# A change to a kernel

A Trainium2 kernel in raw Bass. Each change is traced through the code before it is run; then its result is given, and at the end why.

## The reference

~~~python
import numpy as np
import jax
import jax.numpy as jnp
def _softmax(x, axis=-1):
    return jax.nn.softmax(x, axis=axis)
def _gelu(x):
    return jax.nn.gelu(x, approximate=True)
def _silu(x):
    return jax.nn.silu(x)
def _sigmoid(x):
    return jax.nn.sigmoid(x)
def _layernorm(x, axis=-1, eps=1e-05):
    m = jnp.mean(x, axis=axis, keepdims=True)
    v = jnp.var(x, axis=axis, keepdims=True)
    return (x - m) / jnp.sqrt(v + eps)
def _scatter_add(tgt, idx, src, axis=0):
    return tgt.at[idx].add(src)
def _segment_sum(src, seg, n):
    return jax.ops.segment_sum(src, seg, n)
kernel_name = 'mk_decoder_preln_d1_seqx_r4_526f86'
def setup_inputs(seed: int=0):
    np.random.seed(seed)
    _w = jnp.asarray
    def _rec_inputs():
        import jax
        import jax.numpy as jnp
        _rk = jax.random.key(seed)
        x = 7.22e-05 + 1 * jax.random.normal(jax.random.fold_in(_rk, 1), (4, 512, 512), jnp.float32)
        _lenS = 512 - jax.random.randint(jax.random.fold_in(_rk, 7), (4,), 0, max(1, 512 // 4) + 1, jnp.int32)
        _lenS2 = 512 - jax.random.randint(jax.random.fold_in(_rk, 8), (4,), 0, max(1, 512 // 4) + 1, jnp.int32)
        _ctx_2048P = jax.random.normal(jax.random.fold_in(_rk, 11), (4, 16, 512), jnp.float32)
        _ctx_2048c = jax.random.dirichlet(jax.random.fold_in(_rk, 511), 0.3 * jnp.ones((16,), jnp.float32), (4, 512))
        _ctx_2048t = jnp.einsum('bsk,bkd->bsd', _ctx_2048c, _ctx_2048P)
        _ctx_2048t = _ctx_2048t * jax.lax.rsqrt(jnp.mean(jnp.square(_ctx_2048t)) + 1e-12) * 0.953939
        ctx_2048 = 4.13588e-05 + 0.999923 * (_ctx_2048t + 0.3 * jax.random.normal(jax.random.fold_in(_rk, 611), (4, 512, 512), jnp.float32))
        return (x, ctx_2048)
    x, ctx_2048 = _rec_inputs()
    def _L0_attn_setup():
        import jax, jax.numpy as jnp
        import numpy as np
        B, S, D = (2, 512, 512)
        H, G = (32, 8)
        GS = H // G
        HD = D // H
        key = jax.random.key(seed)
        ks = jax.random.split(key, 5)
        x = jax.random.normal(ks[0], (B, S, D), dtype=jnp.float32)
        Wq = jax.random.normal(ks[1], (D, D), dtype=jnp.float32) * 0.02
        Wk = jax.random.normal(ks[2], (G * HD, D), dtype=jnp.float32) * 0.02
        Wv = jax.random.normal(ks[3], (G * HD, D), dtype=jnp.float32) * 0.02
        Wo = jax.random.normal(ks[4], (D, D), dtype=jnp.float32) * 0.02
        return {'x': x, 'Wq': Wq, 'Wk': Wk, 'Wv': Wv, 'Wo': Wo}
    _L0_attn_all = _L0_attn_setup()
    _L0_attn_in = {k: v for k, v in _L0_attn_all.items() if k in ('Wq', 'Wk', 'Wv', 'Wo')}
    del _L0_attn_all
    def _L0_xattn_setup():
        import jax, jax.numpy as jnp
        import numpy as np
        N_HEAD = 8
        key = jax.random.key(seed)
        k1, k2, k3 = jax.random.split(key, 3)
        b, d, m = (4, 256, 512)
        c, n = (256, 512)
        q = jax.random.normal(k1, (b, d, m), dtype=jnp.float32)
        k = jax.random.normal(k2, (d // d * b, d, n), dtype=jnp.float32).reshape(b, d, n)
        v = jax.random.normal(k3, (b, c, n), dtype=jnp.float32)
        return {'q': q, 'k': k, 'v': v}
    _L0_xattn_all = _L0_xattn_setup()
    _L0_xattn_in = {k: v for k, v in _L0_xattn_all.items() if k in ()}
    del _L0_xattn_all
    def _L0_ffn_setup():
        import jax, jax.numpy as jnp
        import numpy as np
        EPS = 1e-05
        def _quant_weight(w):
            scale = jnp.mean(jnp.abs(w)) + EPS
            wq = jnp.clip(jnp.round(w / scale), -1.0, 1.0)
            return (wq, scale)
        def _quant_act(x):
            s = jnp.max(jnp.abs(x), axis=-1, keepdims=True) / 127.0 + EPS
            xq = jnp.clip(jnp.round(x / s), -128.0, 127.0)
            return (xq, s)
        def _qlinear(x, w):
            wq, ws = _quant_weight(w)
            xq, xs = _quant_act(x)
            y = jnp.einsum('bsi,oi->bso', xq, wq)
            return y * xs * ws
        key = jax.random.key(seed)
        k1, k2, k3, k4 = jax.random.split(key, 4)
        H, I = (512, 2048)
        x = jax.random.normal(k1, (4, 1024, H), dtype=jnp.float32)
        w_gate = jax.random.normal(k2, (I, H), dtype=jnp.float32) * (1.0 / np.sqrt(H))
        w_up = jax.random.normal(k3, (I, H), dtype=jnp.float32) * (1.0 / np.sqrt(H))
        w_down = jax.random.normal(k4, (H, I), dtype=jnp.float32) * (1.0 / np.sqrt(I))
        return {'x': x, 'w_gate': w_gate, 'w_up': w_up, 'w_down': w_down}
    _L0_ffn_all = _L0_ffn_setup()
    _L0_ffn_in = {k: v for k, v in _L0_ffn_all.items() if k in ('w_gate', 'w_up', 'w_down')}
    del _L0_ffn_all
    return {'x': x, 'ctx_2048': ctx_2048, 'L0_attn_Wq': _L0_attn_in['Wq'], 'L0_attn_Wk': _L0_attn_in['Wk'], 'L0_attn_Wv': _L0_attn_in['Wv'], 'L0_attn_Wo': _L0_attn_in['Wo'], 'L0_ffn_w_gate': _L0_ffn_in['w_gate'], 'L0_ffn_w_up': _L0_ffn_in['w_up'], 'L0_ffn_w_down': _L0_ffn_in['w_down']}
def reference(x, ctx_2048, L0_attn_Wq, L0_attn_Wk, L0_attn_Wv, L0_attn_Wo, L0_ffn_w_gate, L0_ffn_w_up, L0_ffn_w_down):
    import jax
    import jax.numpy as jnp
    def _L0_attn_ref(x, Wq, Wk, Wv, Wo):
        import jax, jax.numpy as jnp
        import numpy as np
        B, S, D = (2, 512, 512)
        H, G = (32, 8)
        GS = H // G
        HD = D // H
        b, s, _ = x.shape
        q = (x @ Wq.T).reshape(b, s, G, GS, HD)
        k = (x @ Wk.T).reshape(b, s, G, HD)
        v = (x @ Wv.T).reshape(b, s, G, HD)
        scores = jnp.einsum('bqgjd,bkgd->bgjqk', q, k) / np.sqrt(HD).astype(np.float32)
        qpos = jnp.arange(s)
        mask = qpos[:, None] < qpos[None, :]
        scores = jnp.where(mask, -jnp.inf, scores)
        w = jax.nn.softmax(scores, axis=-1)
        ctx = jnp.einsum('bgjqk,bkgd->bqgjd', w, v).reshape(b, s, D)
        return ctx @ Wo.T
    def _L0_xattn_ref(q, k, v):
        import jax, jax.numpy as jnp
        import numpy as np
        N_HEAD = 8
        b, d, m = q.shape
        c = v.shape[1]
        h = N_HEAD
        qh = q.reshape(b * h, d // h, m)
        kh = k.reshape(b * h, d // h, -1)
        vh = v.reshape(b * h, c // h, -1)
        scale = 1.0 / jnp.sqrt(jnp.asarray(d // h, dtype=q.dtype))
        qk = jnp.einsum('bdm,bdn->bmn', qh, kh) * scale
        sm = jax.nn.softmax(qk, axis=-1)
        ret = jnp.einsum('bmn,bcn->bcm', sm, vh)
        return ret.reshape(b, c, m)
    def _L0_ffn_ref(x, w_gate, w_up, w_down):
        import jax, jax.numpy as jnp
        import numpy as np
        EPS = 1e-05
        def _quant_weight(w):
            scale = jnp.mean(jnp.abs(w)) + EPS
            wq = jnp.clip(jnp.round(w / scale), -1.0, 1.0)
            return (wq, scale)
        def _quant_act(x):
            s = jnp.max(jnp.abs(x), axis=-1, keepdims=True) / 127.0 + EPS
            xq = jnp.clip(jnp.round(x / s), -128.0, 127.0)
            return (xq, s)
        def _qlinear(x, w):
            wq, ws = _quant_weight(w)
            xq, xs = _quant_act(x)
            y = jnp.einsum('bsi,oi->bso', xq, wq)
            return y * xs * ws
        gate = jax.nn.silu(_qlinear(x, w_gate))
        up = _qlinear(x, w_up)
        return _qlinear(gate * up, w_down)
    x = x + _L0_attn_ref(_layernorm(x, axis=-1), L0_attn_Wq, L0_attn_Wk, L0_attn_Wv, L0_attn_Wo)
    x = x + _L0_xattn_ref(_layernorm(x, axis=-1), ctx_2048, ctx_2048)
    x = x + _L0_ffn_ref(_layernorm(x, axis=-1), L0_ffn_w_gate, L0_ffn_w_up, L0_ffn_w_down)
    return x
_drawn_inputs = setup_inputs
def setup_inputs(seed=0):
    import zlib
    import numpy as np
    out = dict(_drawn_inputs(seed))
    spreads = {}
    factors = {'L0_attn_Wq': 8.0, 'L0_attn_Wk': 7.743}
    for name, (base, spread) in spreads.items():
        noise = np.random.default_rng([zlib.crc32(name.encode()), seed]).standard_normal(out[name].shape)
        drawn = base * np.exp(spread * noise) if base else spread * noise
        out[name] = jnp.asarray(drawn.astype(out[name].dtype))
    for name, factor in factors.items():
        out[name] = (out[name] * factor).astype(out[name].dtype)
    return out
~~~

## The kernel

This version passes the check below. Parts that the changes do not touch are left out, as marked.

~~~python
import numpy as np
import concourse.bass as bass
from concourse import mybir
from contextlib import ExitStack
F32 = mybir.dt.float32
F32R = mybir.dt.float32r
BF16 = mybir.dt.bfloat16
ALU = mybir.AluOpType
ACT = mybir.ActivationFunctionType
AX = mybir.AxisListType
P = 128
BATCH, SEQ, DIM = 4, 512, 512
TOKENS = BATCH * SEQ
TILES = TOKENS // P
TPB = SEQ // P
KD = DIM // P
HEADS, GROUPS, HDIM = 32, 8, 16
GSZ = HEADS // GROUPS
XHEADS, XROWS = 8, 64
FF = 2048
KF = FF // P
LN_EPS = 1e-5
Q_EPS = 1e-5
MAGIC = 12582912.0
NEG = -1e30
LOWEST = -3e38
STACK = 96
# ... lines 28 to 39 left out
class Store:
    def __init__(self, nc, ctx, phase, sems_ctx):
        self.nc, self.ctx, self.phase, self.sems_ctx = nc, ctx, phase, sems_ctx
    def sb(self, name, shape, dt=F32):
        return self.ctx.enter_context(self.nc.sbuf_tensor(f"{self.phase}_{name}", shape, dt))
    def ps(self, name, shape, dt=F32):
        return self.ctx.enter_context(self.nc.psum_tensor(f"{self.phase}_{name}", shape, dt))
    def sem(self, name):
        return self.sems_ctx.enter_context(self.nc.semaphore(f"{self.phase}_{name}"))
    def sems(self, name, n=UNROLL):
        return [self.sem(f"{name}{k}") for k in range(n)]
class Steps:
    COUNT = BATCH * GROUPS
    LAST = COUNT + 5
    BLOCKS = GSZ * TPB
    STACK_LOADS = 6
    HEADROWS = GSZ * HDIM
    OUT, TURN = "out", "turn"
    EARLY_STEPS, EARLY_BANKS, BANKS = 2, 2, 4
    RING, RAW = 5, 6
    def __init__(self):
        units = []
        for j in range(0, GSZ, 2):
            units += [((j, 0, 0), (j, 2, P)), ((j, 3, 0),), ((j, 1, 0), (j + 1, 1, 2 * P)), ((j + 1, 0, 0), (j + 1, 2, P)), ((j + 1, 3, 0),)]
        self.units, self.nu = units, len(units)
        self.order = [0, 1, self.OUT, 2, self.TURN] + list(range(3, self.nu))
        self.use = {}
        for i in range(self.LAST):
            for k in self.order:
                if 0 <= i - (4 if k == self.OUT else 1 if k == self.TURN else 0) < self.COUNT:
                    self.use[i, k] = len(self.use)
        self.early = [key for key in self.use if key[0] < self.EARLY_STEPS]
    def bank(self, keep, i, k):
        u = self.use[i, k]
        return keep["p1_early"][u % self.EARLY_BANKS] if u < len(self.early) else keep["p1"][(u - len(self.early)) % self.BANKS]
    def holder(self, i, k):
        u = self.use[i, k]
# ... lines 77 to 82 left out
def first_scores(nc, pe, st, keep, i, k):
# ... lines 84 to 89 left out
    for j, qt, c in st.units[k]:
        w = (qt + 1) * P
        last = nc.tensor.matmul(st.bank(keep, i, k)[:, c:c + w], keep["qs"][0:STACK, s, j, qt * P:(qt + 1) * P], keep["ks"][0:STACK, s, 0:w],
                                start=True, stop=True)
    last.then_inc(keep["p1_full"], 1)
def turn_maxima(nc, pe, st, keep, i):
    if 0 <= i - 1 < st.COUNT:
        pe.wait_ge(keep["p1_used"], st.use[i - 1, st.nu - 1] + 1)
        bank_free(pe, st, keep, i, st.TURN)
        nc.tensor.transpose(st.bank(keep, i, st.TURN)[0:st.BLOCKS, 0:P], keep["mx"][:, (i - 1) % 2, :], keep["ident"][:]).then_inc(keep["p1_full"], 1)
def keep_maxima(nc, dve, st, keep, i, k, junk):
    bank = st.bank(keep, i, k)
    slots = junk.shape[1] // 2
    dve.wait_ge(keep["p1_full"], st.use[i, k] + 1)
    for n, (j, qt, c) in enumerate(st.units[k]):
        w, col = (qt + 1) * P, TPB * j + qt
        dve.sem_inc(keep["dve_passed"], 1)
        best = nc.vector.tensor_tensor_reduce(out=junk[:, 2 * (st.use[i, k] % slots) + n, 0:w], in0=bank[:, c:c + w],
                                              in1=keep["mask_qk"][:, SEQ - w:], scale=1.0, scalar=LOWEST,
                                              op0=ALU.add, op1=ALU.max, accum_out=keep["mx"][:, i % 2, col:col + 1])
    best.then_inc(keep["p1_used"], 1)
def split_maxima(nc, dve, st, keep, i):
    j = i - 1
    maxima = st.bank(keep, i, st.TURN)[0:st.BLOCKS, 0:P]
    mrow = keep["mrow"]
    dve.wait_ge(keep["p1_full"], st.use[i, st.TURN] + 1)
# ... lines 116 to 119 left out
    nc.vector.scalar_tensor_tensor(out=mrow[:, j % st.RING, 1, :], in0=maxima, scalar=-1.0, in1=mrow[:, j % st.RING, 0, :],
                                   op0=ALU.mult, op1=ALU.subtract).then_inc(keep["p1_used"], 1)
def load_stacks(sp, st, scr, keep, i):
    b, g, s = i // GROUPS, i % GROUPS, i % st.RING
    qs, ks = keep["qs"], keep["ks"]
    for t in (g * st.HEADROWS // P, DIM // P):
        if b == BATCH - 1 and t == DIM // P - 1:
# ... lines 127 to 130 left out
    for qpart, count in ((0, 3), (1, 2), (2, 1)):
        rows = slice(first * HDIM, (first + count) * HDIM)
        src = scr["qp"][qpart, bass.ds(DIM * b + st.HEADROWS * g, st.HEADROWS), :].rearrange("(r j) c -> r (j c)", r=HDIM)
        sp.dma_start(qs[rows, s, :, :].rearrange("p j c -> p (j c)"),
                     src.unsqueeze(1).broadcast_to([HDIM, count, GSZ * SEQ])).then_inc(keep["stacks_in"][s], 16)
        sp.dma_start(ks[rows, s, :], scr["kp"][0:count, bass.ds(P * b + HDIM * g, HDIM), :]
                     .rearrange("s r c -> r s c")).then_inc(keep["stacks_in"][s], 16)
        first += count
def load_maxima(sp, st, keep, j):
    sp.wait_ge(keep["p1_used"], st.use[j + 1, st.TURN] + 1)
    for part in range(2):
        sp.dma_start(keep["qs"][STACK + part:STACK + part + 1, j % st.RING, :, :].rearrange("p j c -> p (j c)"),
                     keep["mrow"][:, j % st.RING, part, :]).then_inc(keep["m_in"][j % st.RING], 16)
def place_attention(nc, ctx, keep, st):
    at = {}
    def here(name, shape, dt=F32):
        at[name] = -(-nc.sbuf_base // 32) * 32
        keep[name] = ctx.enter_context(nc.sbuf_tensor(f"b_{name}", shape, dt))
    for name in ("wg", "tok"):
        at[name] = keep["at"][name]
    here("probs", [P, 2, GSZ * sum(SEQ - kb * P for kb in range(TPB))])
    here("junk", [P, 2 * st.BANKS, SEQ], BF16)
    here("osb", [P, 2, SEQ])
    here("wst", [P, st.RAW, 512])
    def over(name, shape, place, dt=F32):
        keep["a_" + name] = nc.alloc_sbuf_tensor_at(f"a_{name}", shape, dt, offset=place)
    KB = 1024
    over("parts", [P, DIM // P + 1, 3, SEQ], at["wg"], BF16)
    over("wst", [P, 3, FF], at["wg"] + 15 * KB)
    over("rest", [P, 2, SEQ], at["wg"] + 39 * KB)
    over("vts", [P, SEQ], at["wg"] + 43 * KB)
    W = DIM + 2 * P
    over("wraw", [P, KD, W], at["tok"])
    over("x", [P, TPB, DIM], at["tok"] + 12 * KB)
    over("absjunk", [P, 2, FF], at["tok"] + 20 * KB, BF16)
    over("junk", [P, 2 * st.EARLY_BANKS, SEQ], at["tok"] + 28 * KB, BF16)
    over("xhi", [P, 2, KD, SEQ], at["probs"], F32R)
    over("xlo", [P, 2, KD, SEQ], at["probs"] + 16 * KB, F32R)
    over("xn", [P, TPB, DIM], at["probs"] + 32 * KB)
    over("whi", [P, KD, W], at["junk"], F32R)
    over("wlo", [P, KD, W], at["wst"], F32R)
    bank = {n: ctx.enter_context(nc.psum_tensor(f"ab_{n}", [P, SEQ], F32)) for n in ("e0", "e1", "t0", "t1", "j0", "j1", "j2", "pv")}
# ... lines 173 to 176 left out
def attention(nc, io, scr, keep):
    st = Steps()
    with ExitStack() as ctx:
# ... lines 180 to 182 left out
        block = ctx.enter_context(nc.Block())
# ... lines 184 to 199 left out
        @block.tensor
# ... lines 201 to 203 left out
def project_qkv(nc, ctx, io, scr, keep, st):
# ... lines 205 to 207 left out
    W = DIM + 2 * P
# ... lines 209 to 211 left out
    PJ = 3
# ... lines 213 to 215 left out
    veps = m.sb("veps", [P, TPB]); veps_done = m.sem("veps_done")
    asum = m.sb("asum", [P, 3, BATCH]); tsum = m.sb("tsum", [P, 3])
# ... lines 218 to 224 left out
    x0_in, w_in = m.sems("x0_in", TPB), {t: m.sem(f"w_in_{t}") for t in ("wk", "wq", "wv")}
    wof_in = m.sem("wof_in")
    consts, ident_z = m.sem("consts"), m.sem("ident_z")
    ones_set = m.sem("ones_set")
    w_high = m.sem("w_high")
    w_split = m.sem("w_split")
    x_in, stat_done, aggr_done, rstd_done, normed = (m.sem(s) for s in ("x_in", "stat", "aggr", "rstd", "normed"))
    transposed, hi_done, lo_done = m.sem("transposed"), m.sem("hi_done"), m.sem("lo_done")
    projected, part_h, rest_done, part_m, part_l = (m.sem(s) for s in ("projected", "part_h", "rest_done", "part_m", "part_l"))
    parts_out = keep["parts_out"]
    v_projected, v_read, v_turned, v_kept = m.sem("v_projected"), m.sem("v_read"), m.sem("v_turned"), m.sem("v_kept")
    wst_in = m.sems("wst_in", 3)
    abs_done, total, scaled = m.sem("abs_done"), m.sem("total"), m.sem("scaled")
    wo_high, padded = m.sem("wo_high"), m.sem("padded")
    x_d = io["x"].rearrange("(b t p) c -> b p t c", b=BATCH, p=P)
# ... lines 240 to 248 left out
    def sync(sp):
# ... lines 250 to 270 left out
        for b in range(BATCH):
            more = b + 1 < BATCH
            if b + 2 < BATCH:
# ... lines 274 to 290 left out
            elif b == 2:
                sp.wait_ge(w_split, len(TILE_ORDER))
                sp.dma_start(wraw[:, :, 0:DIM], io["wo"].rearrange("(k p) n -> p k n", p=P)).then_inc(wof_in, 16)
                load_stacks(sp, st, scr, keep, 2)
                load_stacks(sp, st, scr, keep, 3)
            if more:
                store_parts(b, 4)
    def gpsimd(pool):
        nc.gpsimd.memset(keep["minus_half"][:], -0.5)
        nc.gpsimd.memset(keep["ident"][:], 0.0)
        nc.gpsimd.memset(keep["identb"][:], 0.0)
        nc.gpsimd.memset(keep["mask_qk"][:], 0.0)
        nc.gpsimd.memset(keep["mask_kq"][:], 0.0).then_inc(ident_z, 1)
        pool.wait_ge(ident_z, 1)
        for name in ("ident", "identb"):
            nc.gpsimd.affine_select(out=keep[name][:], in_=keep[name][:], compare_op=ALU.not_equal, fill=1.0,
                                    base=0, pattern=[[-1, P]], channel_multiplier=1)
        nc.gpsimd.affine_select(out=keep["mask_qk"][:, SEQ - P:], in_=keep["mask_qk"][:, SEQ - P:],
                                compare_op=ALU.is_ge, fill=NEG, base=0, pattern=[[-1, P]], channel_multiplier=1)
        nc.gpsimd.affine_select(out=keep["mask_kq"][:], in_=keep["mask_kq"][:], compare_op=ALU.is_ge, fill=NEG,
                                base=0, pattern=[[0, GSZ], [1, P]], channel_multiplier=-1).then_inc(consts, 1)
        def deviations(n, b, tiles):
            pool.wait_ge(aggr_done, TPB * b + tiles.stop)
            pool.sem_inc(keep["pool_passed"], 1)
            nc.gpsimd.tensor_scalar(veps[:, tiles], mv[:, tiles, 1], LN_EPS, None, ALU.add).then_inc(veps_done, 1)
            pool.wait_ge(veps_done, n + 1)
            if due(TPB * b):
                pool.wait_ge(normed, TPB * b)
            nc.gpsimd.tensor_tensor(rstd[:, tiles], veps[:, tiles], keep["minus_half"][:, tiles], ALU.pow).then_inc(rstd_done, 1)
        def part(g):
            b, n = divmod(g, NT)
            t = PARTED[n]
# ... lines 323 to 330 left out
            nc.gpsimd.tensor_tensor(parts[:, t, 2, :], rest[:, g % 2, :], parts[:, t, 1, :], ALU.subtract).then_inc(part_l, 1)
# ... lines 332 to 334 left out
        nc.gpsimd.memset(keep["v"][:, :, :, HDIM:2 * HDIM], 1.0).then_inc(padded, 1)
        pool.wait_ge(padded, 1)
        nc.gpsimd.memset(keep["ks"][STACK:P, :, :], 1.0).then_inc(padded, 1)
        pool.wait_ge(padded, 2)
        for b in range(BATCH):
            if b + 1 < BATCH:
# ... lines 341 to 343 left out
        t, g = PARTED[NT - 1], NT * BATCH - 1
        pool.wait_ge(part_l, g + 1)
        pool.wait_ge(part_h, g + 1)
        pool.dma_start(scr["qp"][:, bass.ds(DIM * (BATCH - 1) + P * t, P), :].rearrange("s r c -> r s c"),
                       parts[:, t, :, :]).then_inc(keep["last_out"], 16)
    def scalar(act):
# ... lines 350 to 372 left out
        def keep_v(b):
            act.wait_ge(v_turned, b + 1)
            nc.scalar.activation(keep["v"][:, GROUPS * b:GROUPS * (b + 1), :, 0:HDIM].rearrange("p g t d -> p t g d"),
                                 pv.rearrange("p t (g d) -> p t g d", d=HDIM), ACT.Copy).then_inc(v_kept, 1)
# ... lines 377 to 384 left out
        for b in range(BATCH):
            more = b + 1 < BATCH
# ... lines 387 to 402 left out
    def vector(dve):
# ... lines 404 to 411 left out
        def normalise(b, t):
            nc.vector.tensor_scalar(xn[:, t, :], x[:, t, :], mv[:, t, 0:1], rstd[:, t:t + 1], ALU.subtract,
                                    ALU.mult).then_inc(normed, 1)
        def split(b, t):
            dve.wait_ge(hi_done, TPB * b + t + 1)
            nc.vector.tensor_tensor(xlo[:, b % 2, :, columns(t)], turned(b, t), xhi[:, b % 2, :, columns(t)].bitcast(F32),
                                    ALU.subtract).then_inc(lo_done, 1)
        def split_weights(n):
            t = TILE_ORDER[n]
            dve.wait_ge(w_high, n + 1)
            nc.vector.tensor_tensor(wlo[:, :, columns(t)], wraw[:, :, columns(t)], whi[:, :, columns(t)].bitcast(F32),
                                    ALU.subtract).then_inc(w_split, 1)
        def remainder(b, n):
# ... lines 425 to 428 left out
            nc.vector.tensor_tensor(rest[:, g % 2, :], pj[g % PJ][:], parts[:, t, 0, :], ALU.subtract).then_inc(rest_done, 1)
# ... lines 430 to 453 left out
        dve.wait_ge(consts, 1)
        for b in range(BATCH):
# ... lines 456 to 488 left out
            if not more:
                dve.wait_ge(total, 1)
                nc.vector.reduce_sum(tsum[:], tr[0][:, 0, 0:3 * BATCH].rearrange("p (w b) -> p w b", w=3), AX.X).then_inc(scaled, 1)
# ... lines 492 to 497 left out
    def tensor(pe):
# ... lines 499 to 503 left out
        pe.wait_ge(consts, 1)
        def turn(b, t):
# ... lines 506 to 508 left out
            for k in range(KD):
                last = nc.tensor.transpose(turned(b, t)[:, k, :], xn[:, t, k * P:(k + 1) * P], keep["ident"][:])
            last.then_inc(transposed, 1)
        def turn_v(b):
            pe.wait_ge(v_read, b + 1)
            for t in range(TPB):
                last = nc.tensor.transpose(pv[:, t, :], vts[:, t * P:(t + 1) * P], keep["ident"][:])
            last.then_inc(v_turned, 1)
        def tile(b, idx):
# ... lines 518 to 520 left out
            if t == V_TILE:
                if b > 0:
                    pe.wait_ge(v_kept, b)
                bank = pv.rearrange("p t c -> p (t c)")
            else:
# ... lines 526 to 528 left out
                bank = pj[g % PJ][:]
            n = 0
            for k in range(KD):
                for wp, xp in ((whi, xhi), (whi, xlo), (wlo, xhi)):
                    last = nc.tensor.matmul(bank, wp[:, k, columns(t)], xp[:, b % 2, k, :], start=n == 0, stop=n == 3 * KD - 1)
                    n += 1
            last.then_inc(v_projected if t == V_TILE else projected, 1)
        def early(b, idx):
            for i, k in early_after(b, idx):
                if k == st.TURN:
                    turn_maxima(nc, pe, st, keep, i)
# ... lines 540 to 546 left out
        for b in range(BATCH):
            more = b + 1 < BATCH
# ... lines 549 to 566 left out
            if not more:
                pe.wait_ge(abs_done, 3 * BATCH)
                nc.tensor.matmul(tr[0][:, 0, 0:3 * BATCH], ones[:], asum[:].rearrange("p w b -> p (w b)"), start=True,
# ... lines 570 to 572 left out
    keep.update(padded=padded, rest_done=rest_done, part_l=part_l, lo_done=lo_done, scaled=scaled, v_kept=v_kept)
    return {"sync": sync, "gpsimd": gpsimd, "scalar": scalar, "vector": vector, "tensor": tensor}
def self_attention(nc, ctx, io, scr, keep, st):
    STEPS, LAST = st.COUNT, st.LAST
    BANKS2 = 3
    OUT, TURN = st.OUT, st.TURN
    HEADROWS = st.HEADROWS
    m = Store(nc, ctx, "b", keep["semaphores"])
    qs, ks, mx = keep["qs"], keep["ks"], keep["mx"]
    width = [SEQ - kb * P for kb in range(TPB)]
    at = [GSZ * sum(width[:kb]) for kb in range(TPB)]
    probs, junk, osb, wst = (keep[n] for n in ("probs", "junk", "osb", "wst"))
    rec = m.sb("rec", [P, 2, TPB, GSZ])
    tok = keep["tok"]
    PART, FETCH = 512, 3
    p2, pv = keep["p2"], keep["pv"]
    p1_full, p1_used, m_in = keep["p1_full"], keep["p1_used"], keep["m_in"]
    scores, exps = m.sem("scores"), m.sem("exps")
    weighted, osb_full = m.sem("weighted"), m.sem("osb_full")
    rec_done = m.sem("rec_done")
    wst_in, wq1, wq2 = m.sems("wst_in", FETCH), m.sem("wq1"), m.sem("wq2")
    EXPS = []
    for kb in range(TPB):
        EXPS.append((kb, 0, GSZ, 0, P))
        rest = width[kb] - P
        if rest:
            EXPS += [(kb, j, SEQ // rest, P, rest) for j in range(0, GSZ, SEQ // rest)]
    EXPS_OF = [sum(e[0] <= kb for e in EXPS) for kb in range(TPB)]
    NE = len(EXPS)
    def pblock(s, kb):
        return probs[:, s, at[kb]:at[kb] + GSZ * width[kb]].rearrange("p (j w) -> p j w", j=GSZ)
    def sync(sp):
        for i in range(st.EARLY_STEPS, LAST):
            j = i - 2
            if 0 < j < STEPS:
                load_maxima(sp, st, keep, j)
            n = i + 1
            if UNROLL <= n < STEPS:
                if due(n - st.RING + 1):
                    sp.wait_ge(scores, NE * (n - st.RING + 1))
                load_stacks(sp, st, scr, keep, n)
    def gpsimd(pool):
        weights = (("w_gate", keep["wg"]), ("w_up", keep["wu"]), ("w_down", keep["wd"]))
        PARTS = KD * FF // PART
        def load(t):
            if t >= 3 * PARTS:
                return
            if due(t - st.RAW + 1):
                pool.wait_ge(wq2, t - st.RAW + 1)
            pool.dma_start(wst[:, t % st.RAW, :], io[weights[t // PARTS][0]][:, bass.ds(PART * (t % PARTS), PART)]).then_inc(wst_in[t % FETCH], 16)
        def quantise(t):
            w, start = t // PARTS, PART * (t % PARTS)
            pool.wait_ge(wst_in[t % FETCH], 16 * (t // FETCH + 1))
            load(t + FETCH)
            raw = wst[:, t % st.RAW, :]
            out = weights[w][1][:].rearrange("p k n -> p (k n)")[:, start:start + PART]
            nc.gpsimd.tensor_scalar(raw, raw, keep["winv"][:, w:w + 1], MAGIC, ALU.mult, ALU.add).then_inc(wq1, 1)
            pool.wait_ge(wq1, t + 1)
            nc.gpsimd.tensor_scalar(out, raw, MAGIC, None, ALU.subtract).then_inc(wq2, 1)
            pool.wait_ge(wq2, t + 1)
            nc.gpsimd.tensor_scalar(out, out, 1.0, -1.0, ALU.min, ALU.max)
        NPARTS = BATCH * (DIM // P + 1)
        pool.wait_ge(keep["rest_done"], NPARTS)
        for t in range(FETCH):
            load(t)
        pool.wait_ge(keep["part_l"], NPARTS)
        for t, out in enumerate(keep["parts_out"]):
            pool.wait_ge(out, 16 * (BATCH - 1 if t == DIM // P - 1 else BATCH))
        pool.wait_ge(keep["last_out"], 16)
        pool.wait_ge(keep["scaled"], 3)
        for t in range(3 * PARTS):
            quantise(t)
    def scalar(act):
        for i in range(LAST):
            j, j3 = i - 2, i - 3
            def exponential(n):
                if not 0 <= j < STEPS:
                    return
                kb, j0, nj, c, w = EXPS[n]
                if n == 0 and due(j - 1):
                    act.wait_ge(weighted, j - 1)
                act.wait_ge(scores, NE * j + n + 1)
                nc.scalar.activation(pblock(j % 2, kb)[:, j0:j0 + nj, c:c + w],
                                     p2[(NE * j + n) % BANKS2][:, 0:nj * w].rearrange("p (j c) -> p j c", j=nj),
                                     ACT.Exp, scale=float(HDIM) ** -0.5).then_inc(exps, 1)
            for n in range(5):
                exponential(n)
            if 0 <= j3 < STEPS:
                act.wait_ge(weighted, j3 + 1)
                if due(j3 - 1):
                    act.wait_ge(p1_full, st.use[j3 + 2, OUT] + 1)
                nc.scalar.activation(osb[:, j3 % 2, :], pv[:], ACT.Copy).then_inc(osb_full, 1)
            for n in range(5, NE):
                exponential(n)
    def vector(dve):
        def keep_outputs(i):
            j = i - 4
            dve.wait_ge(p1_full, st.use[i, OUT] + 1)
            turned = st.bank(keep, i, OUT)[:].rearrange("p (t j d) -> p t j d", t=TPB, j=GSZ)
            nc.vector.reciprocal(rec[:, j % 2, :, :], turned[:, :, :, HDIM]).then_inc(rec_done, 1)
            dve.wait_ge(rec_done, j + 1)
            b, g = j // GROUPS, j % GROUPS
            nc.vector.tensor_tensor(tok[:, TPB * b:TPB * (b + 1), HEADROWS * g:HEADROWS * (g + 1)].rearrange("p t (j d) -> p t j d", j=GSZ),
                                    turned[:, :, :, 0:HDIM], rec[:, j % 2, :, :].unsqueeze(3).broadcast_to([P, TPB, GSZ, HDIM]),
                                    ALU.mult).then_inc(p1_used, 1)
        for i in range(st.EARLY_STEPS, LAST):
            for k in st.order:
                if (i, k) not in st.use:
                    continue
                if k == OUT:
                    keep_outputs(i)
                elif k == TURN:
# ... lines 685 to 687 left out
    def tensor(pe):
# ... lines 689 to 691 left out
        for i in range(st.EARLY_STEPS, LAST):
            j2, j3, j4 = i - 2, i - 3, i - 4
            def turn_outputs():
                if 0 <= j4 < STEPS:
                    pe.wait_ge(osb_full, j4 + 1)
                    bank_free(pe, st, keep, i, OUT)
                    for t in range(TPB):
                        last = nc.tensor.transpose(st.bank(keep, i, OUT)[:, t * P:(t + 1) * P], osb[:, j4 % 2, t * P:(t + 1) * P], keep["ident"][:])
                    last.then_inc(p1_full, 1)
            def second_scores(n):
                if not 0 <= j2 < STEPS:
                    return
                kb, j0, nj, c, w = EXPS[n]
                s, unit = j2 % st.RING, NE * j2 + n
                if n == 0:
                    pe.wait_ge(m_in[s], 32 * (j2 // st.RING + 1))
                if due(unit - BANKS2 + 1):
                    pe.wait_ge(exps, unit - BANKS2 + 1)
                else:
                    pe.wait_ge(keep["rest_done"], BATCH * (DIM // P + 1) - BANKS2 + unit + 1)
                bank = p2[unit % BANKS2][:, 0:nj * w]
                last = nc.tensor.matmul(bank, ks[0:STACK + 2, s, kb * P:(kb + 1) * P],
                                        qs[0:STACK + 2, s, j0:j0 + nj, kb * P + c:kb * P + c + w], start=True, stop=c > 0)
                if c == 0:
                    last = nc.tensor.matmul(bank, keep["identb"][:], keep["mask_kq"][:].rearrange("p j c -> p (j c)"), start=False, stop=True)
                last.then_inc(scores, 1)
            def weigh(kb):
                if not 0 <= j3 < STEPS:
                    return
                if kb == 0:
                    if due(j3):
                        pe.wait_ge(osb_full, j3)
                    else:
                        pe.wait_ge(keep["v_kept"], BATCH)
                pe.wait_ge(exps, NE * j3 + EXPS_OF[kb])
                v = keep["v"][:, j3, kb, :]
                for j in range(GSZ):
                    last = nc.tensor.matmul(pv[2 * HDIM * j:2 * HDIM * (j + 1), kb * P:], v, pblock(j3 % 2, kb)[:, j, :],
                                            start=kb == 0, stop=kb == TPB - 1, skip_group_check=True)
                if kb == TPB - 1:
                    last.then_inc(weighted, 1)
            def F(k):
                first_scores(nc, pe, st, keep, i, k)
            S, W = second_scores, weigh
            F(0); S(0); F(1); S(1)
            turn_outputs()
            F(2); S(2)
            turn_maxima(nc, pe, st, keep, i)
            F(3); S(3)
            F(4); S(4)
            W(0); W(1); W(2); W(3)
            F(5); S(5); F(6); S(6); F(7); S(7); F(8); S(8); F(9); S(9); S(10)
    return {"sync": sync, "gpsimd": gpsimd, "scalar": scalar, "vector": vector, "tensor": tensor}
def rest_of_layer(nc, io, scr, keep, out):
    H = XROWS
    RUNS = DIM // H
    HEADS_X = BATCH * XHEADS
    PAIRS = HEADS_X // 2
    SCALE = float(XROWS) ** -0.5
    BANKS = 3
    PSLOTS, QSLOTS, LSLOTS = 5, 4, 3
    NB = FF // 512
    with ExitStack() as ctx:
# ... lines 755 to 757 left out
        def placed(name, shape, dt=F32):
            at = -(-nc.sbuf_base // 32) * 32
            return m.sb(name, shape, dt), at
        def over(name, shape, at, dt=F32):
            return nc.alloc_sbuf_tensor_at(f"r_{name}", shape, dt, offset=at)
# ... lines 763 to 781 left out
        ht = [over(f"ht{k}", [P, KF, P], at, BF16) for k, at in enumerate((kh_at, kh_at + 2 * KF * P))]
# ... lines 783 to 794 left out
        C = {n: m.sem("c_" + n) for n in ("turned", "hi", "lo", "projected", "x1", "stat", "aggr", "veps", "rstd", "normed", "xh", "xl")}
        k_in, qh_in, ql_in, m_in, vt_in = m.sems("k_in", 2), m.sems("qh_in"), m.sems("ql_in", LSLOTS), m.sems("m_in", 2), m.sems("vt_in", 2)
        padded = m.sem("padded")
        kh_done, kl_done = m.sem("kh_done"), m.sem("kl_done")
        p1_full, p1_used = m.sem("p1_full"), m.sem("p1_used")
        scores, p2_used, halved, summed, weighted = (m.sem(s) for s in ("scores", "p2_used", "halved", "summed", "weighted"))
        mt_done = m.sem("mt_done")
        first_total, second_total = m.sem("first_total"), m.sem("second_total")
        few_in, inv_done, inv_out, rden_in = (m.sem(s) for s in ("few_in", "inv_done", "inv_out", "rden_in"))
        y_kept, y_done, x2_done = m.sem("y_kept"), m.sem("y_done"), m.sem("x2_done")
        y_out = m.sems("y_out")
        S = {n: m.sem("f_" + n) for n in ("veps", "ix", "stat", "aggr", "rstd", "xscale", "factors", "xr", "xq", "gate", "up", "silu",
                                          "prod", "hpart", "hscale", "fh", "cd", "hr", "hq", "down", "y", "x_turned", "zt", "h_turned", "ht")}
        block = ctx.enter_context(nc.Block())
# ... lines 809 to 851 left out
        def _(sp):
            def load_context_rows(p):
                sp.dma_start(k2[:, p % 2, :], io["ctx"][P * p:P * (p + 1), :]).then_inc(k_in[p % 2], 16)
            def load_query_rows(p):
                sp.wait_ge(stored[p % UNROLL], 32 * (p // UNROLL + 1))
                if due(STEP * 2 * (p - QSLOTS + 1)):
                    sp.wait_ge(scores, STEP * 2 * (p - QSLOTS + 1))
                sp.dma_start(qh[:, p % QSLOTS, :].bitcast(F32), scr["xh"][P * p:P * (p + 1), :]).then_inc(qh_in[p % UNROLL], 16)
            def load_query_low(p):
                if due(STEP * 2 * (p - LSLOTS + 1)):
                    sp.wait_ge(scores, STEP * 2 * (p - LSLOTS + 1))
                sp.dma_start(ql[:, p % LSLOTS, :].bitcast(F32), scr["xl"][P * p:P * (p + 1), :]).then_inc(ql_in[p % LSLOTS], 16)
            def load_maxima(p):
# ... lines 865 to 867 left out
                if due(STEP * 2 * (p - 1)):
                    sp.wait_ge(scores, STEP * 2 * (p - 1))
# ... lines 870 to 948 left out
        def _(pool):
# ... lines 950 to 1000 left out
            def round_tokens(j):
# ... lines 1002 to 1004 left out
                nc.gpsimd.tensor_scalar(zn[:, s, :], zn[:, s, :], ix[:, s:s + 1], MAGIC, ALU.mult, ALU.add).then_inc(S["xr"], 1)
            def feed(i):
# ... lines 1007 to 1009 left out
                if 0 <= j < TILES:
# ... lines 1011 to 1013 left out
                    for n in range(2):
                        half = slice(n * FF // 2, (n + 1) * FF // 2)
                        nc.gpsimd.tensor_scalar(h[:, s, half], h[:, s, half], fh[:, s:s + 1], MAGIC, ALU.mult, ALU.add).then_inc(S["hr"], 1)
# ... lines 1017 to 1032 left out
        def _(act):
# ... lines 1034 to 1050 left out
            def keys(p):
                act.wait_ge(k_in[p % 2], 16 * (p // 2 + 1))
                if due(STEP * 2 * (p - UNROLL + 1)):
                    act.wait_ge(scores, STEP * 2 * (p - UNROLL + 1))
# ... lines 1055 to 1063 left out
            def attend_context(i):
                j = i - 4
                def exponential(n):
# ... lines 1067 to 1080 left out
                    act.wait_ge(scores, STEP * j + n + 1)
# ... lines 1082 to 1108 left out
            def quantised(j):
# ... lines 1110 to 1114 left out
                nc.scalar.activation(zq[:, j % 2, :], zn[:, j % 2, :], ACT.Copy, bias=-MAGIC).then_inc(S["xq"], 1)
            def feed(i):
# ... lines 1117 to 1127 left out
                def quantised_products(n):
# ... lines 1129 to 1135 left out
                    nc.scalar.activation(hq[:, j % 2, half], h[:, j % 2, half], ACT.Copy, bias=-MAGIC).then_inc(S["hq"], 1)
# ... lines 1137 to 1173 left out
        def _(dve):
# ... lines 1175 to 1179 left out
            def attend_output(i):
                if i < TILES:
                    dve.wait_ge(C["hi"], i + 1)
                    nc.vector.tensor_tensor(lo[:, i % 2, :, :], tr[i % 2], hi[:, i % 2, :, :].bitcast(F32),
                                            ALU.subtract).then_inc(C["lo"], 1)
                j = i - 3
                if 0 <= j < TILES:
                    dve.wait_ge(C["xh"], j + 1)
                    nc.vector.tensor_tensor(xl[:, j % UNROLL, :], xn[:, j % 2, :], xh[:, j % UNROLL, :].bitcast(F32),
                                            ALU.subtract).then_inc(C["xl"], 1)
# ... lines 1190 to 1206 left out
            def turn_maxima(p):
                dve.wait_ge(p1_used, STEP * 2 * (p + 1))
                if p >= 2:
                    dve.wait_ge(m_in[p % 2], 64 * (p // 2))
                nc.vector.transpose(mt[:, p % 2, :], mx[:, p % 2, :]).then_inc(mt_done, 1)
            def keys_low(p):
                dve.wait_ge(kh_done, p + 1)
                if due(STEP * 2 * (p - 1)):
                    dve.wait_ge(scores, STEP * 2 * (p - 1))
                nc.vector.tensor_tensor(kl[:, p % 2, :], k2[:, p % 2, :], kh[:, p % UNROLL, :].bitcast(F32), ALU.subtract).then_inc(kl_done, 1)
# ... lines 1217 to 1251 left out
            def scale_tokens(j):
# ... lines 1253 to 1257 left out
                nc.vector.tensor_scalar(zn[:, s, :], tok[:, j, :], mv[:, s, 0:1], rstd[:, c], ALU.subtract, ALU.mult).then_inc(S["xscale"], 1)
# ... lines 1259 to 1345 left out
        def _(pe):
            def attend_output(i):
                if i < TILES:
                    if due(i - 1):
                        pe.wait_ge(C["lo"], i - 1)
                    for k in range(KD):
                        last = nc.tensor.transpose(tr[i % 2][:, k, :], tok[:, i, k * P:(k + 1) * P], keep["ident"][:])
                    last.then_inc(C["turned"], 1)
                j = i - 1
                if 0 <= j < TILES:
# ... lines 1356 to 1359 left out
                    for k in range(KD):
                        for xp, wp in ((hi, "wo_hi"), (hi, "wo_lo"), (lo, "wo_hi")):
                            last = nc.tensor.matmul(pj[j % 2][:], xp[:, j % 2, k, :], keep[wp][:, k, :], start=n == 0,
                                                    stop=n == 3 * KD - 1)
                            n += 1
                    last.then_inc(C["projected"], 1)
# ... lines 1366 to 1382 left out
            def second_scores(j, b):
# ... lines 1384 to 1392 left out
                for term, (left, right) in enumerate(((kh[:, p % UNROLL, :], qh[:, p % QSLOTS, :]), (kl[:, p % 2, :], qh[:, p % QSLOTS, :]),
                                                      (kh[:, p % UNROLL, :], ql[:, p % LSLOTS, :]), (unit, mrows[:, p % 2, :]))):
                    for a in range(2):
# ... lines 1396 to 1402 left out
                        last = nc.tensor.matmul(p2_bank("s", j, 2 * b + a)[:], weights, right[rows, :], start=term == 0, stop=term == 3)
                        if term == 3:
                            last.then_inc(scores, 1)
            def weigh(p, nb):
# ... lines 1407 to 1413 left out
                for a in range(2):
                    last = nc.tensor.matmul(pn[a * H:(a + 1) * H, :], vt[:, 2 * (p % 2) + a, nb, :], probs[:, 2 * (p % 2) + a, nb, :],
                                            start=nb == 0, stop=nb == KD - 1, skip_group_check=True)
                if nb == KD - 1:
                    last.then_inc(weighted, 1)
            def sum_probs(p):
# ... lines 1420 to 1427 left out
                for a in range(2):
                    last = nc.tensor.matmul(p2_bank("sum", p)[a * H:(a + 1) * H, :], keep["ones64"][:], total[:, 2 * (p % 2) + a, :], start=True, stop=True)
                last.then_inc(summed, 1)
# ... lines 1431 to 1447 left out
            def feed(i):
                def gate_up(n):
# ... lines 1450 to 1458 left out
                    for bank, w, free, full in ((pg, "wg", "silu", "gate"), (pu, "wu", "prod", "up")):
                        if due(g - len(bank) + 1):
                            pe.wait_ge(S[free], g - len(bank) + 1)
                        for k in range(KD):
                            last = nc.tensor.matmul(bank[g % len(bank)][:], zt[:, j % 2, k, :], keep[w][:, k, n * 512:(n + 1) * 512],
                                                    start=k == 0, stop=k == KD - 1)
                        last.then_inc(S[full], 1)
                def turn_products(j, n):
# ... lines 1467 to 1473 left out
                    for k in range(2 * KD):
                        at = n * FF // 2 + k * P
                        last = nc.tensor.transpose(ptr[:, k, :], hq[:, j % 2, at:at + P], keep["identb"][:])
                    last.then_inc(S["h_turned"], 1)
                def down(j, first=0, count=KF):
# ... lines 1479 to 1487 left out
                    for k in range(first, first + count):
                        if k % (KF // 2) == 0:
                            pe.wait_ge(S["ht"], 2 * j + k // (KF // 2) + 1)
                        last = nc.tensor.matmul(pf[j % 2][:], ht[j % 2][:, k, :], keep["wd"][:, k, :], start=k == 0, stop=k == KF - 1)
                    if first + count == KF:
                        last.then_inc(S["down"], 1)
# ... lines 1494 to 1510 left out
            def turn_tokens(j):
# ... lines 1512 to 1520 left out
                for k in range(KD):
                    last = nc.tensor.transpose(ptr[:, k, :], zq[:, j % 2, k * P:(k + 1) * P], keep["identb"][:])
                last.then_inc(S["x_turned"], 1)
# ... lines 1524 to 1530 left out
def decoder(nc, io, out):
    scr = {
        "qp": nc.dram_tensor("q_parts", (3, TOKENS, SEQ), BF16).ap(),
        "kp": nc.dram_tensor("k_parts", (3, BATCH * P, SEQ), BF16).ap(),
        "xh": nc.dram_tensor("x1_normed_high", (TOKENS, DIM), F32).ap(),
        "xl": nc.dram_tensor("x1_normed_low", (TOKENS, DIM), F32).ap(),
        "inv": nc.dram_tensor("inverse_sums", (BATCH * XHEADS * DIM // XROWS, XROWS), F32).ap(),
    }
    with ExitStack() as ctx:
        def sb(name, shape, dt=F32):
            return ctx.enter_context(nc.sbuf_tensor(name, shape, dt))
        def sems(name, n):
            return [ctx.enter_context(nc.semaphore(f"{name}{k}")) for k in range(n)]
        keep = {
            "semaphores": ctx,
            "dve_passed": ctx.enter_context(nc.semaphore("dve_passed")), "pool_passed": ctx.enter_context(nc.semaphore("pool_passed")),
            "ident": sb("ident", [P, P]), "identb": sb("identb", [P, P], BF16), "ones64": sb("ones64", [P, XROWS]),
            "wscale": sb("wscale", [P, 3]), "winv": sb("winv", [P, 3]), "minus_half": sb("minus_half", [P, TPB]),
        }
        keep["parts_out"], keep["stacks_in"], keep["m_in"] = sems("parts_out", DIM // P + 1), sems("stacks_in", Steps.RING), sems("m_in", Steps.RING)
        for name in ("p1_full", "p1_used", "m_high", "last_out"):
            keep[name] = ctx.enter_context(nc.semaphore(name))
        keep["at"] = {}
        for name, shape, dt in (("wg", [P, KD, FF], BF16), ("wu", [P, KD, FF], BF16), ("wd", [P, KF, DIM], BF16), ("tok", [P, TILES, DIM], F32)):
            keep["at"][name] = -(-nc.sbuf_base // 32) * 32
            keep[name] = sb(name, shape, dt)
        with ExitStack() as early:
            for name in ("wo_hi", "wo_lo"):
                keep[name] = ctx.enter_context(nc.sbuf_tensor(name, [P, KD, DIM], F32R, side="right"))
            for name, shape, dt in (("mask_qk", [P, SEQ], BF16), ("mask_kq", [P, GSZ, P], BF16), ("v", [P, BATCH * GROUPS, TPB, 2 * HDIM], F32),
                                    ("qs", [P, Steps.RING, GSZ, SEQ], BF16), ("ks", [P, Steps.RING, SEQ], BF16), ("mx", [P, 2, GSZ * TPB], F32),
                                    ("mrow", [GSZ * TPB, Steps.RING, 2, P], BF16)):
                keep[name] = early.enter_context(nc.sbuf_tensor(name, shape, dt, side="right"))
            attention(nc, io, scr, keep)
        rest_of_layer(nc, io, scr, keep, out)
def layouts(inputs):
    a = {k: np.asarray(v) for k, v in inputs.items()}
    ctx = a["ctx_2048"]
    def rows(w, k):
        return np.ascontiguousarray(w.reshape(k, P, -1).transpose(1, 0, 2).reshape(P, -1))
    return {
        "x": np.ascontiguousarray(a["x"].reshape(TOKENS, DIM)),
        "ctx": np.ascontiguousarray(ctx.reshape(TOKENS, DIM)),
        "ctx_t": np.ascontiguousarray(ctx.reshape(BATCH * XHEADS, XROWS, DIM).transpose(0, 2, 1)),
        "wq": np.ascontiguousarray(a["L0_attn_Wq"].reshape(GROUPS, GSZ, HDIM, DIM).transpose(3, 0, 2, 1).reshape(DIM, DIM)),
# ... lines 1576 to 1579 left out
def kernel(**inputs):
# ... lines 1581 to 1584 left out
    io = {k: nc.dram_tensor(f"in_{k}", a.shape, mybir.dt.from_np(a.dtype), kind="ExternalInput").ap() for k, a in arrays.items()}
# ... lines 1586 to 1588 left out
    return got.results[0]["out"].reshape(BATCH, SEQ, DIM)
~~~

## The check

Each version is built for the chip and then run in the instruction-level simulator with its race detector on. The run must end, and the outputs must be finite and agree with the reference within bounds. A version can fail by a data race, a semaphore race, a deadlock, NaN or inf, wrong values, a read of memory that it has not written, or a refusal by the build. The simulator fills memory that was never written with NaN and refuses most reads of bytes that still belong to an earlier tile.

## Change 1, to the kernel above

~~~diff
--- before.py
+++ after.py
@@ -299,16 +299,13 @@
         nc.gpsimd.memset(keep["minus_half"][:], -0.5)
         nc.gpsimd.memset(keep["ident"][:], 0.0)
         nc.gpsimd.memset(keep["identb"][:], 0.0)
-        nc.gpsimd.memset(keep["mask_qk"][:], 0.0)
-        nc.gpsimd.memset(keep["mask_kq"][:], 0.0).then_inc(ident_z, 1)
+        nc.gpsimd.memset(keep["mask_qk"][:], 0.0).then_inc(ident_z, 1)
         pool.wait_ge(ident_z, 1)
         for name in ("ident", "identb"):
             nc.gpsimd.affine_select(out=keep[name][:], in_=keep[name][:], compare_op=ALU.not_equal, fill=1.0,
                                     base=0, pattern=[[-1, P]], channel_multiplier=1)
         nc.gpsimd.affine_select(out=keep["mask_qk"][:, SEQ - P:], in_=keep["mask_qk"][:, SEQ - P:],
-                                compare_op=ALU.is_ge, fill=NEG, base=0, pattern=[[-1, P]], channel_multiplier=1)
-        nc.gpsimd.affine_select(out=keep["mask_kq"][:], in_=keep["mask_kq"][:], compare_op=ALU.is_ge, fill=NEG,
-                                base=0, pattern=[[0, GSZ], [1, P]], channel_multiplier=-1).then_inc(consts, 1)
+                                compare_op=ALU.is_ge, fill=NEG, base=0, pattern=[[-1, P]], channel_multiplier=1).then_inc(consts, 1)
         def deviations(n, b, tiles):
             pool.wait_ge(aggr_done, TPB * b + tiles.stop)
             pool.sem_inc(keep["pool_passed"], 1)
@@ -589,7 +586,7 @@
     p1_full, p1_used, m_in = keep["p1_full"], keep["p1_used"], keep["m_in"]
     scores, exps = m.sem("scores"), m.sem("exps")
     weighted, osb_full = m.sem("weighted"), m.sem("osb_full")
-    rec_done = m.sem("rec_done")
+    rec_done, masked = m.sem("rec_done"), m.sem("masked")
     wst_in, wq1, wq2 = m.sems("wst_in", FETCH), m.sem("wq1"), m.sem("wq2")
     EXPS = []
     for kb in range(TPB):
@@ -598,6 +595,7 @@
         if rest:
             EXPS += [(kb, j, SEQ // rest, P, rest) for j in range(0, GSZ, SEQ // rest)]
     EXPS_OF = [sum(e[0] <= kb for e in EXPS) for kb in range(TPB)]
+    DIAGONAL = [n for n, e in enumerate(EXPS) if e[3] == 0]
     NE = len(EXPS)
     def pblock(s, kb):
         return probs[:, s, at[kb]:at[kb] + GSZ * width[kb]].rearrange("p (j w) -> p j w", j=GSZ)
@@ -628,9 +626,14 @@
             out = weights[w][1][:].rearrange("p k n -> p (k n)")[:, start:start + PART]
             nc.gpsimd.tensor_scalar(raw, raw, keep["winv"][:, w:w + 1], MAGIC, ALU.mult, ALU.add).then_inc(wq1, 1)
             pool.wait_ge(wq1, t + 1)
-            nc.gpsimd.tensor_scalar(out, raw, MAGIC, None, ALU.subtract).then_inc(wq2, 1)
+            nc.gpsimd.tensor_scalar(out, raw, MAGIC, 1.0, ALU.subtract, ALU.min).then_inc(wq2, 1)
             pool.wait_ge(wq2, t + 1)
-            nc.gpsimd.tensor_scalar(out, out, 1.0, -1.0, ALU.min, ALU.max)
+            nc.gpsimd.tensor_scalar(out, out, -1.0, 1.0, ALU.max, ALU.min)
+        def mask_block(j, kb):
+            pool.wait_ge(exps, NE * j + DIAGONAL[kb] + 1)
+            block = pblock(j % 2, kb)[:, :, 0:P]
+            nc.gpsimd.affine_select(out=block, in_=block, compare_op=ALU.is_ge, fill=0.0, base=0, pattern=[[0, GSZ], [1, P]],
+                                    channel_multiplier=-1).then_inc(masked, 1)
         NPARTS = BATCH * (DIM // P + 1)
         pool.wait_ge(keep["rest_done"], NPARTS)
         for t in range(FETCH):
@@ -640,8 +643,19 @@
             pool.wait_ge(out, 16 * (BATCH - 1 if t == DIM // P - 1 else BATCH))
         pool.wait_ge(keep["last_out"], 16)
         pool.wait_ge(keep["scaled"], 3)
-        for t in range(3 * PARTS):
-            quantise(t)
+        t = 0
+        for j in range(STEPS):
+            mask_block(j, 0)
+            mask_block(j, 1)
+            due_parts = min(3 * PARTS, 3 * PARTS * (j + 1) // (STEPS - 3))
+            if t < due_parts:
+                quantise(t)
+                t += 1
+            mask_block(j, 2)
+            mask_block(j, 3)
+            if t < due_parts:
+                quantise(t)
+                t += 1
     def scalar(act):
         for i in range(LAST):
             j, j3 = i - 2, i - 3
@@ -710,11 +724,8 @@
                 else:
                     pe.wait_ge(keep["rest_done"], BATCH * (DIM // P + 1) - BANKS2 + unit + 1)
                 bank = p2[unit % BANKS2][:, 0:nj * w]
-                last = nc.tensor.matmul(bank, ks[0:STACK + 2, s, kb * P:(kb + 1) * P],
-                                        qs[0:STACK + 2, s, j0:j0 + nj, kb * P + c:kb * P + c + w], start=True, stop=c > 0)
-                if c == 0:
-                    last = nc.tensor.matmul(bank, keep["identb"][:], keep["mask_kq"][:].rearrange("p j c -> p (j c)"), start=False, stop=True)
-                last.then_inc(scores, 1)
+                nc.tensor.matmul(bank, ks[0:STACK + 2, s, kb * P:(kb + 1) * P],
+                                 qs[0:STACK + 2, s, j0:j0 + nj, kb * P + c:kb * P + c + w], start=True, stop=True).then_inc(scores, 1)
             def weigh(kb):
                 if not 0 <= j3 < STEPS:
                     return
@@ -724,6 +735,7 @@
                     else:
                         pe.wait_ge(keep["v_kept"], BATCH)
                 pe.wait_ge(exps, NE * j3 + EXPS_OF[kb])
+                pe.wait_ge(masked, TPB * j3 + kb + 1)
                 v = keep["v"][:, j3, kb, :]
                 for j in range(GSZ):
                     last = nc.tensor.matmul(pv[2 * HDIM * j:2 * HDIM * (j + 1), kb * P:], v, pblock(j3 % 2, kb)[:, j, :],
@@ -1557,7 +1569,7 @@
         with ExitStack() as early:
             for name in ("wo_hi", "wo_lo"):
                 keep[name] = ctx.enter_context(nc.sbuf_tensor(name, [P, KD, DIM], F32R, side="right"))
-            for name, shape, dt in (("mask_qk", [P, SEQ], BF16), ("mask_kq", [P, GSZ, P], BF16), ("v", [P, BATCH * GROUPS, TPB, 2 * HDIM], F32),
+            for name, shape, dt in (("mask_qk", [P, SEQ], BF16), ("v", [P, BATCH * GROUPS, TPB, 2 * HDIM], F32),
                                     ("qs", [P, Steps.RING, GSZ, SEQ], BF16), ("ks", [P, Steps.RING, SEQ], BF16), ("mx", [P, 2, GSZ * TPB], F32),
                                     ("mrow", [GSZ * TPB, Steps.RING, 2, P], BF16)):
                 keep[name] = early.enter_context(nc.sbuf_tensor(name, shape, dt, side="right"))
~~~

### Trace

1. Hunks in order.
 - Constants: the `mask_kq` memset and select go. `ident_z` now rides on the `mask_qk` memset and `consts` on the `mask_qk` select.
 - New semaphore `masked`, and new list `DIAGONAL`.
 - `quantise`: the min moves into the second op, and the third op becomes max then min.
 - New `mask_block(j, kb)` selects in place in `probs` on GpSimd.
 - The Pool main loop interleaves masks with quantise parts.
 - `second_scores`: one matmul per unit, with no mask matmul.
 - `weigh`: extra wait on `masked`.
 - The `mask_kq` allocation goes, which is 4*128*2 = 1024 bytes per partition.

2. Does `ident_z` still cover the memsets? It had followed five memsets and now follows four, with `mask_qk` last. Each Pool core works on its own partitions and takes its own instructions in turn. The selects touch the same partitions as the memsets, so no core reads another's bytes. `consts` rides on the last select, after both identities. One increment each, and the waiters need 1. This closes.

3. Does anything still read `keep["mask_kq"]`? The printed readers were the memset, the select and the second matmul of `second_scores`; all three are removed. `identb` remains for the FFN transposes.

4. `EXPS` by hand. kb=0 has width 512 and gives (0,0,4,0,128), then rest 384 with SEQ//384=1, four entries: n=0..4. kb=1 gives n=5, then rest 256 with step 2: n=6,7. kb=2 gives n=8, then rest 128: n=9. kb=3 gives n=10. NE=11, `DIAGONAL`=[0,5,8,10], `EXPS_OF`=[5,8,10,11]. `mask_block(j, kb)` waits `exps` >= 11j + 1, 6, 9, 11. ACT alone increments `exps`, once per exponential in order, so each value identifies its diagonal write.

5. Is the right triangle cleared? `block = pblock(j % 2, kb)[:, :, 0:P]` is [128,4,128], with keys on partitions and queries free. The select value is q - k, since the pattern is [[0,GSZ],[1,P]] with multiplier -1. Entries with q >= k stay and the others become 0. Columns 0:P of block kb are queries kb*P onward, so both offsets agree. This is the same triangle the bf16 mask used. Off-diagonal columns hold later queries and need no mask. The operand is fp32 in SBUF, legal for GpSimd; no PSUM is touched.

6. Does the select race with neighbouring exponentials? ACT n=1 writes head 0 columns 128:512 while Pool writes columns 0:128 of four heads. The rows interleave in address but share no byte. For kb=1, n=6,7 write columns 128:384 while Pool has 0:128. Disjoint.

7. PE reading `probs`: `weigh(kb)` waits `exps` >= 11*j3 + `EXPS_OF[kb]`, then `masked` >= 4*j3 + kb + 1. Pool increments `masked` in order (j,0),(j,1),(j,2),(j,3). For j3=0, kb=2 the need is 3, met by the third select. For j3=31, kb=3 it is 128 = 32*4, the final count. The increment sits on the select, so data has landed.

8. Slot reuse: ACT for j writes `probs[j%2]` after `weighted` >= j-1, meaning step j-2 was fully weighed. At j=2 the need is 1. That weighing waited for all four selects of step 0, so Pool's accesses are ordered transitively. For j=0,1 the slots are first written by ACT, and Pool waits for that ACT write.

9. Cycle question. In PE iteration i, S(0..4) of step i-2 precede W of step i-3. The selects of i-3 need `exps` up to 11(i-3)+11, issued from iteration i-1. ACT's n=5.. of step i-3 follow its output copy, which waits on `weighted` for i-4; PE gave that in iteration i-1 before S(5). Pool waits for nothing from PE beyond those exponentials. Before the loop Pool waits on `rest_done`, `part_l`, `parts_out`, `last_out` and `scaled`, all from the projection phase, none needing a weighing of this phase by the printed lines. No cycle appears.

10. Are all weight parts done? PARTS = 4*2048/512 = 16, so 48 parts. `due_parts` = min(48, 48*(j+1)//29): j=0 gives 1, j=1 gives 3, j=14 gives 24, j=28 gives 48. The step never grows by more than 2, and two slots exist per step, so t reaches 48 at j=28. Steps 29..31 only mask. Prefetch: `load(t+3)` waits `wq2` >= t-2, already reached in `quantise(t)`. The wait `wst_in[t%3]` >= 16*(t//3+1) has one load in flight per semaphore, because the next load on it is issued only after that wait.

11. Quantise arithmetic: raw = w*winv + MAGIC rounds; then min(raw - MAGIC, 1) holds integers up to 1, and max(-1), min(1) clamps. The result is the same ternary value. Raw is last read by the op that increments `wq2`, so the raw slot frees properly. The third op follows a wait on `wq2` and is ordered for later readers by the block end, outside this hunk's counts.

12. PSUM: a diagonal unit had `stop=c > 0` and then a closing matmul. Now each unit is one start/stop group with one `scores` increment, so 11 per step stand. Bank reuse still waits on `exps`.

13. Does exponentiating unmasked scores misbehave? The maxima still come from masked first scores, so a future key can exceed its query's maximum. q components have deviation about 22.6*0.16 = 3.6 and k about 3.5, so scaled scores have deviation near 12.7. Rows with 128 or more visible keys have a large maximum. Row 0 sees only itself, and the difference has deviation near 18, more for a long q. fp32 exp overflows at about 88.7. Over 128 row-0 queries with 127 future keys each, averaging over the length of q gives roughly 0.2 expected overflows, in clumps. Rows 1 and up add little, since their maximum rises. An inf there would lie strictly in k > q, and the select replaces rather than multiplies, so `weigh` would see 0. Only a finiteness check on ACT's write could object, or one on the select's read of `block`.

14. Accuracy: masked entries used to be exp(-1e30*0.25), which is 0, and are now exactly 0. The sums formed through the ones columns of `v` see the same zeros. Space shrinks by 1 KiB on the right side, and one semaphore is added.

15. Weighing: the riskiest new access is Pool's in-place write to `probs` between ACT and PE. It is closed by `pe.wait_ge(masked, TPB * j3 + kb + 1)` on one side and `pool.wait_ge(exps, ...)` on the other. The remaining exposure is a transient inf in a row-0 future key, which the estimate makes unlikely. A pass is expected.

Verdict before the run: it passes the check (chance of passing: 80 in 100).

### Result

The version produced NaN or inf.

~~~text
NonfiniteError: dt.float32@ab_j2_set:[[512, 128], [1, 512]]_acted has 89 nonfinite elements, 0.13580322265625%
~~~

## Trying a fix

Step 13 found it: an unmasked future key overflows `ACT.Exp`. The 89 of 512 x 128 elements lie in such a unit, likely step 0's first on `ab_j2`; only its estimate was wrong. The scores need a cap before `Exp`; a VectorE minimum keeps GpSimd's masks.

~~~diff
--- before.py
+++ after.py
@@ -587,5 +587,5 @@
     scores, exps = m.sem("scores"), m.sem("exps")
     weighted, osb_full = m.sem("weighted"), m.sem("osb_full")
-    rec_done, masked = m.sem("rec_done"), m.sem("masked")
+    rec_done, masked, clipped = m.sem("rec_done"), m.sem("masked"), m.sem("clipped")
     wst_in, wq1, wq2 = m.sems("wst_in", FETCH), m.sem("wq1"), m.sem("wq2")
     EXPS = []
@@ -667,4 +667,6 @@
                     act.wait_ge(weighted, j - 1)
                 act.wait_ge(scores, NE * j + n + 1)
+                if n in DIAGONAL:
+                    act.wait_ge(clipped, TPB * j + DIAGONAL.index(n) + 1)
                 nc.scalar.activation(pblock(j % 2, kb)[:, j0:j0 + nj, c:c + w],
                                      p2[(NE * j + n) % BANKS2][:, 0:nj * w].rearrange("p (j c) -> p j c", j=nj),
@@ -690,6 +692,16 @@
                                     turned[:, :, :, 0:HDIM], rec[:, j % 2, :, :].unsqueeze(3).broadcast_to([P, TPB, GSZ, HDIM]),
                                     ALU.mult).then_inc(p1_used, 1)
+        def clip(j, kb):
+            if 0 <= j < STEPS:
+                unit = NE * j + DIAGONAL[kb]
+                dve.wait_ge(scores, unit + 1)
+                bank = p2[unit % BANKS2][:, 0:GSZ * P]
+                nc.vector.tensor_scalar(bank, bank, 64.0, None, ALU.min).then_inc(clipped, 1)
+        clip_before = {0: (3, 3), 1: (2, 0), 6: (2, 1), 9: (2, 2)}
         for i in range(st.EARLY_STEPS, LAST):
             for k in st.order:
+                if k in clip_before:
+                    lag, kb = clip_before[k]
+                    clip(i - lag, kb)
                 if (i, k) not in st.use:
                     continue
~~~

Visible scores lie at or near 0, so a cap of 64 leaves them; a future key gives at most exp(16), which the select replaces. VectorE takes units 0, 5, 8 and 10 in TensorE's order, unit 10 before the next step's first maxima, so no cycle appears. `clipped` ends at 128. One semaphore is added. The first run stopped early, so the GpSimd masks and interleaved quantising remain untested; a pass is still likelier. Chance of passing: 82 in 100.

The patched version passed the check.

The run confirms that capping the diagonal scores at 64 ends the failure, and that the masks and interleaved quantising pass; the patched version was not run on a chip. It cures the fault and keeps the whole change. Each diagonal `Exp` now also waits for VectorE through `clipped`. The cause's "likely step 0's first" rests on left-out bank assignments and stays unconfirmed. The try's "Visible scores lie at or near 0" should read at most about 0: each row's maximum over its visible keys has been subtracted, so many visible scores lie well below 0, and the minimum with 64 leaves those unchanged too.

## Why change 1 failed

The check's rule decides: a version fails by NaN or inf, and the run shows that this reaches an intermediate value, not only the outputs. Before the change, NEG from `keep["mask_kq"]` entered each diagonal score before the `Exp`, so a future key gave 0 however large its score. On a chip, `weigh` waits on `masked` and should read 0.0, so likely only the checker objects.

The trace in hindsight. Step 13 reached the mechanism, then discounted it: "the estimate makes unlikely" in step 15 rests on its "roughly 0.2 expected overflows". That average assumes Gaussian scores with the spreads that the step computes. The message shows 89 nonfinite elements in one tile, so that model or its dismissal of later rows ("add little") does not describe the run. What explains the excess is not shown.

The step also wrote "Only a finiteness check on ACT's write could object" without weighing that the check lists "NaN or inf" as a failure of its own, beside its demand that the outputs be finite. The printed code left the exponent of a future key without a bound, so an average over assumed inputs could not close the suspicion. The patched version supplies such a bound.

The counts of steps 4, 7 and 10 hold: `EXPS`, 128 for `masked`, and 48 weight parts by step 28.

To carry over. When a mask moves from before an exponential to after it, check that the subtracted maximum covers the entries now left unmasked. If it does not, the exponential can overflow even though a later select discards the result.
